# Pipelined prologue: deeper input buffering, normalisation moved to ScalarE, and head pair 0's projection, RoPE and norm bound computed in 512-column pieces

A Trainium2 kernel in raw Bass for eight cores, reviewed for correctness before it was run.

## The reference

~~~python
import numpy as np
import jax
import jax.numpy as jnp
def _softmax(x, axis=-1):
    return jax.nn.softmax(x, axis=axis)
def _gelu(x):
    return jax.nn.gelu(x, approximate=True)
def _silu(x):
    return jax.nn.silu(x)
def _sigmoid(x):
    return jax.nn.sigmoid(x)
def _layernorm(x, axis=-1, eps=1e-5):
    m = jnp.mean(x, axis=axis, keepdims=True)
    v = jnp.var(x, axis=axis, keepdims=True)
    return (x - m) / jnp.sqrt(v + eps)
def _scatter_add(tgt, idx, src, axis=0):
    return tgt.at[idx].add(src)
def _segment_sum(src, seg, n):
    return jax.ops.segment_sum(src, seg, n)
kernel_name = 'mk_recurrent_d1_jaxref_1024_8ab2b6'
def setup_inputs(seed: int = 0):
    np.random.seed(seed)
    _w = jnp.asarray
    def _L0_attn_setup():
        import jax, jax.numpy as jnp
        import numpy as np
        D_MODEL = 1024
        NUM_HEADS = 16
        D_K = D_MODEL // NUM_HEADS
        ROPE_THETA = 10000.0
        def _apply_rope(t):
            S, dk = (t.shape[-2], t.shape[-1])
            inv_freq = 1.0 / ROPE_THETA ** (jnp.arange(0, dk, 2) / dk)
            angles = jnp.outer(jnp.arange(S), inv_freq)
            cos = jnp.repeat(jnp.cos(angles), 2, axis=-1).astype(t.dtype)
            sin = jnp.repeat(jnp.sin(angles), 2, axis=-1).astype(t.dtype)
            t_even = t[..., 0::2]
            t_odd = t[..., 1::2]
            t_rot = jnp.stack([-t_odd, t_even], axis=-1).reshape(t.shape)
            return t * cos + t_rot * sin
        key = jax.random.key(seed)
        kx, kq, kk, kv, ko = jax.random.split(key, 5)
        B, S = (4, 2048)
        std = (2.0 / (D_MODEL + D_MODEL)) ** 0.5
        def w(k):
            return jax.random.truncated_normal(k, -3.0, 3.0, (D_MODEL, D_MODEL), jnp.float32) * std
        return {'x': jax.random.normal(kx, (B, S, D_MODEL), jnp.float32), 'Wq': w(kq), 'Wk': w(kk), 'Wv': w(kv), 'Wo': w(ko)}
    _L0_attn_in = _L0_attn_setup()
    def _L0_ffn_setup():
        import jax, jax.numpy as jnp
        import numpy as np
        B, S, H, F, G = (8, 2048, 1024, 4096, 128)
        EPS = 1e-05
        def _dequant(q, scales, g):
            K, N = q.shape
            w = (q.astype(jnp.float32) - 128.0).reshape(K // g, g, N) * scales[:, None, :]
            return w.reshape(K, N)
        key = jax.random.key(seed)
        ks = jax.random.split(key, 8)
        x = jax.random.normal(ks[0], (B, S, H), dtype=jnp.float32)
        ln_gamma = jnp.ones((H,), jnp.float32)
        ln_beta = jnp.zeros((H,), jnp.float32)
        fc1_q = jax.random.randint(ks[1], (H, F), 0, 256, dtype=jnp.int32)
        fc2_q = jax.random.randint(ks[2], (F, H), 0, 256, dtype=jnp.int32)
        fc1_scales = jax.random.uniform(ks[3], (H // G, F), jnp.float32) * 0.02 + 0.001
        fc2_scales = jax.random.uniform(ks[4], (F // G, H), jnp.float32) * 0.02 + 0.001
        fc1_bias = jax.random.normal(ks[5], (F,), jnp.float32) * 0.02
        fc2_bias = jax.random.normal(ks[6], (H,), jnp.float32) * 0.02
        return {'x': x, 'ln_gamma': ln_gamma, 'ln_beta': ln_beta, 'fc1_q': fc1_q, 'fc1_scales': fc1_scales, 'fc1_bias': fc1_bias, 'fc2_q': fc2_q, 'fc2_scales': fc2_scales, 'fc2_bias': fc2_bias}
    _L0_ffn_in = _L0_ffn_setup()
    _d = {
        "L0_attn_x": _L0_attn_in["x"],
        "L0_attn_Wq": _L0_attn_in["Wq"],
        "L0_attn_Wk": _L0_attn_in["Wk"],
        "L0_attn_Wv": _L0_attn_in["Wv"],
        "L0_attn_Wo": _L0_attn_in["Wo"],
        "L0_ffn_ln_gamma": _L0_ffn_in["ln_gamma"],
        "L0_ffn_ln_beta": _L0_ffn_in["ln_beta"],
        "L0_ffn_fc1_q": _L0_ffn_in["fc1_q"],
        "L0_ffn_fc1_scales": _L0_ffn_in["fc1_scales"],
        "L0_ffn_fc1_bias": _L0_ffn_in["fc1_bias"],
        "L0_ffn_fc2_q": _L0_ffn_in["fc2_q"],
        "L0_ffn_fc2_scales": _L0_ffn_in["fc2_scales"],
        "L0_ffn_fc2_bias": _L0_ffn_in["fc2_bias"],
    }
    _x0 = _d["L0_attn_x"]
    _d["L0_attn_x"] = jax.random.normal(jax.random.fold_in(jax.random.key(seed), 1), (8, 2048, 1024), dtype=_x0.dtype)
    del _x0
    return _d
def reference(L0_attn_x, L0_attn_Wq, L0_attn_Wk, L0_attn_Wv, L0_attn_Wo, L0_ffn_ln_gamma, L0_ffn_ln_beta, L0_ffn_fc1_q, L0_ffn_fc1_scales, L0_ffn_fc1_bias, L0_ffn_fc2_q, L0_ffn_fc2_scales, L0_ffn_fc2_bias):
    def _L0_attn_ref(x, Wq, Wk, Wv, Wo):
        import jax, jax.numpy as jnp
        import numpy as np
        D_MODEL = 1024
        NUM_HEADS = 16
        D_K = D_MODEL // NUM_HEADS
        ROPE_THETA = 10000.0
        def _apply_rope(t):
            S, dk = (t.shape[-2], t.shape[-1])
            inv_freq = 1.0 / ROPE_THETA ** (jnp.arange(0, dk, 2) / dk)
            angles = jnp.outer(jnp.arange(S), inv_freq)
            cos = jnp.repeat(jnp.cos(angles), 2, axis=-1).astype(t.dtype)
            sin = jnp.repeat(jnp.sin(angles), 2, axis=-1).astype(t.dtype)
            t_even = t[..., 0::2]
            t_odd = t[..., 1::2]
            t_rot = jnp.stack([-t_odd, t_even], axis=-1).reshape(t.shape)
            return t * cos + t_rot * sin
        B, S, D = x.shape
        H, dk = (NUM_HEADS, D_K)
        q = jnp.einsum('bsi,io->bso', x, Wq).reshape(B, S, H, dk).swapaxes(1, 2)
        k = jnp.einsum('bsi,io->bso', x, Wk).reshape(B, S, H, dk).swapaxes(1, 2)
        v = jnp.einsum('bsi,io->bso', x, Wv).reshape(B, S, H, dk).swapaxes(1, 2)
        q = _apply_rope(q)
        k = _apply_rope(k)
        scores = jnp.einsum('bhqd,bhkd->bhqk', q, k) / dk ** 0.5
        causal = jnp.tril(jnp.ones((S, S), dtype=bool))
        scores = jnp.where(causal, scores, -jnp.inf)
        attn = jax.nn.softmax(scores, axis=-1)
        out = jnp.einsum('bhqk,bhkd->bhqd', attn, v)
        out = out.swapaxes(1, 2).reshape(B, S, D)
        return jnp.einsum('bsi,io->bso', out, Wo)
    def _L0_ffn_ref(x, ln_gamma, ln_beta, fc1_q, fc1_scales, fc1_bias, fc2_q, fc2_scales, fc2_bias):
        import jax, jax.numpy as jnp
        import numpy as np
        B, S, H, F, G = (8, 2048, 1024, 4096, 128)
        EPS = 1e-05
        def _dequant(q, scales, g):
            K, N = q.shape
            w = (q.astype(jnp.float32) - 128.0).reshape(K // g, g, N) * scales[:, None, :]
            return w.reshape(K, N)
        residual = x
        mu = jnp.mean(x, axis=-1, keepdims=True)
        var = jnp.mean(jnp.square(x - mu), axis=-1, keepdims=True)
        h = (x - mu) * jax.lax.rsqrt(var + EPS) * ln_gamma + ln_beta
        hf = h.reshape(-1, H)
        w1 = _dequant(fc1_q, fc1_scales, G)
        y = hf @ w1 + fc1_bias
        y = jax.nn.silu(y)
        w2 = _dequant(fc2_q, fc2_scales, G)
        z = y @ w2 + fc2_bias
        return residual + 0.5 * z.reshape(residual.shape)
    x = L0_attn_x
    xn = _layernorm(x, axis=-1)
    s = _L0_attn_ref(xn, L0_attn_Wq, L0_attn_Wk, L0_attn_Wv, L0_attn_Wo)
    g = _silu(_L0_ffn_ref(xn, L0_ffn_ln_gamma, L0_ffn_ln_beta, L0_ffn_fc1_q, L0_ffn_fc1_scales, L0_ffn_fc1_bias, L0_ffn_fc2_q, L0_ffn_fc2_scales, L0_ffn_fc2_bias))
    x = x + s * g
    return x
~~~

## The kernel before

This version passed the check below.

Parts that the change does not touch are left out, as marked.

~~~python
import numpy as np
import ml_dtypes
from contextlib import ExitStack
import concourse.bass as bass
import concourse.mybir as mybir
from concourse.bass_utils import run_bass_kernel_spmd
F32 = mybir.dt.float32
BF16 = mybir.dt.bfloat16
I32 = mybir.dt.int32
AF = mybir.ActivationFunctionType
ALU = mybir.AluOpType
AX = mybir.AxisListType
S = 2048
D = 1024
H = 16
DK = 64
F = 4096
NT = S // 128
NCH = D // 128
NFC = F // 128
NP = H // 2
EPS = 1e-5
LN8 = float(np.log(0.125))
BASE = 16896
TOP = 229344
class Eng:
    def __init__(self, sem):
# ... lines 28 to 30 left out
        self.seen = {}
    def do(self, fn):
        self.items.append(fn)
    def tick(self, fn):
        self.n += 1
        self.items.append(lambda e: fn(e).then_inc(self.sem, 1))
        return (self.sem, self.n)
    def wait(self, *toks):
        for tok in toks:
            if tok is None:
# ... lines 41 to 44 left out
            self.seen[sem.num] = v
            self.items.append(lambda e, sem=sem, v=v: e.wait_ge(sem, v))
    def dma(self, slot, out, in_):
        slot.n += 16
        self.items.append(lambda e: e.dma_start(out=out, in_=in_).then_inc(slot.sem, 16))
        return (slot.sem, slot.n)
class Slot:
    def __init__(self, sem):
        self.sem = sem
        self.n = 0
def fap(t, dims, offset=0):
    return bass.AP(t, offset, [[t.shape[1], 128]] + [list(d) for d in dims])
def build_nc():
    nc = bass.Bass("TRN2", target_bir_lowering=False)
    nc.sbuf_base = TOP
    x_d = nc.dram_tensor("x", [S, D], F32, kind="ExternalInput")
    wq_d = nc.dram_tensor("wq", [NP * 128, D], F32, kind="ExternalInput")
    wk_d = nc.dram_tensor("wk", [NP * 128, D], F32, kind="ExternalInput")
    wv_d = nc.dram_tensor("wv", [D, D], F32, kind="ExternalInput")
    wo_d = nc.dram_tensor("wo", [D, D], F32, kind="ExternalInput")
    gam_d = nc.dram_tensor("ln_gamma", [128, NCH], F32, kind="ExternalInput")
    bet_d = nc.dram_tensor("ln_beta", [128, NCH], F32, kind="ExternalInput")
    q1_d = nc.dram_tensor("fc1_q", [NFC * 128, D], I32, kind="ExternalInput")
    s1_d = nc.dram_tensor("fc1_scales", [NFC, D], F32, kind="ExternalInput")
    b1_d = nc.dram_tensor("fc1_bias", [128, NFC], F32, kind="ExternalInput")
    q2_d = nc.dram_tensor("fc2_q", [F, D], I32, kind="ExternalInput")
    s2_d = nc.dram_tensor("fc2_scales", [NFC, D], F32, kind="ExternalInput")
    b2_d = nc.dram_tensor("fc2_bias", [D], F32, kind="ExternalInput")
    ths_d = nc.dram_tensor("ths", [128, S], F32, kind="ExternalInput")
    thc_d = nc.dram_tensor("thc", [128, S], F32, kind="ExternalInput")
    idn_d = nc.dram_tensor("ident", [128, 128], F32, kind="ExternalInput")
    msk_d = nc.dram_tensor("cmask", [128, 128], F32, kind="ExternalInput")
    out_d = nc.dram_tensor("out", [S, D], F32, kind="ExternalOutput")
    y_d = nc.dram_tensor("y_spill", [8 * 128, NFC * 256], BF16, kind="Internal")
    w1_d = nc.dram_tensor("w1_deq", [NFC * 128, D], BF16, kind="Internal")
    w2_d = nc.dram_tensor("w2_deq", [F, D], BF16, kind="Internal")
    g2_d = nc.dram_tensor("g2_row", [16, 128], F32, kind="Internal")
    def at(name, cols, dt, off):
        return nc.alloc_sbuf_tensor_at(name, [128, cols], dt, offset=off).ap().tensor
    pos = [BASE]
    def const(name, cols, dt, size):
        off = pos[0]
        pos[0] += (cols * size + 31) // 32 * 32
        return at(name, cols, dt, off)
    gam = const("gam", NCH, F32, 4)
    bet = const("bet", NCH, F32, 4)
    b1 = const("b1", NFC, F32, 4)
    b2h = const("b2h", D, F32, 4)
    idn = const("idn", 128, BF16, 2)
    idn_f = const("idn_f", 128, F32, 4)
    msk = const("msk", 128, BF16, 2)
    ones64 = const("ones64", 64, BF16, 2)
    hsel = const("hsel", 32, BF16, 2)
    ones_row = const("ones_row", 128, BF16, 2)
    mv = const("mv", 2 * NT, F32, 4)
    bst = const("bst", 24, F32, 4)
    r1 = const("r1", NT, F32, 4)
    lnv = const("lnv", NT, F32, 4)
    g2t = const("g2t", NT, F32, 4)
    g2b = const("g2b", 128, F32, 4)
    eps = const("eps", 1, F32, 4)
    ln8 = const("ln8", 1, F32, 4)
    nm = const("nm", 2, F32, 4)
    nm2 = const("nm2", 4, F32, 4)
    stb = const("stb", 2, BF16, 2)
    negub = const("negub", NP, F32, 4)
    def region(size):
        off = pos[0]
# ... lines 113 to 115 left out
    RA, RB, RC = region(32768), region(32768), region(32768)
    RD = region(16384)
    RE = region(20480)
    RF = region(12288)
    RG = region(18432)
    RH = region(8192)
    RI = region(8192)
    RK = region(20480)
    xn = at("xn", NCH * S, BF16, RA)
    v_tm = at("v_tm", NT * D, BF16, RB)
    o_fm = at("o_fm", NP * S, BF16, RC)
    qb = [[at(f"qk{i}{j}", S, BF16, RD + 8192 * i + 4096 * j) for j in range(2)] for i in range(2)]
    raw = [at(f"raw{j}", S, BF16, RE + 4096 * j) for j in range(2)]
    swp = [at(f"swp{j}", S, BF16, RE + 8192 + 4096 * j) for j in range(2)]
    sq = at("sq", S, BF16, RE + 16384)
    pbuf = [at(f"pb{i}", 1024, BF16, RF + 2048 * i) for i in range(6)]
    linv = [at(f"linv{i}", 512, F32, RG + 2048 * i) for i in range(2)]
    wqk = [[at(f"wqk{i}{j}", 1024, BF16, RH + 4096 * i + 2048 * j) for j in range(2)] for i in range(2)]
    cos_t = at("cos_t", S, BF16, RI)
    sin_t = at("sin_t", S, BF16, RI + 4096)
    dq_at = [(RK, RK + 8192, RK + 16384), (RK + 4096, RK + 12288, RK + 18432), (RG + 4096, RG + 8192, RG + 12288)]
    dqi = [at(f"dqi{i}", 1024, I32, dq_at[i][0]) for i in range(3)]
    dqs = [at(f"dqs{i}", 1024, F32, dq_at[i][1]) for i in range(3)]
    dqo = [at(f"dqo{i}", 1024, BF16, dq_at[i][2]) for i in range(3)]
    xbuf = [at(f"xbuf{i}", D, F32, RK + 4096 * i) for i in range(4)]
    xnb = [at(f"xnb{i}", D, BF16, RK + 16384 + 2048 * i) for i in range(2)]
    wv = [at(f"wv{p}", NCH * 256, BF16, RC + 4096 * (4 + p)) for p in range(4)]
    ths = at("ths_sb", S, F32, RG)
    thc = at("thc_sb", S, F32, RG + 8192)
    g2_rep = at("g2_rep", S, BF16, RI)
    w2a = at("w2a", 16 * D, BF16, RB)
    w2b = at("w2b", 16 * D, BF16, RD)
    w1t = [at(f"w1t{i}", D, BF16, RH + 2048 * i) for i in range(4)]
    yst = [at(f"yst{i}", S, BF16, RF + 4096 * i) for i in range(3)]
    wo = at("wo_sb", NCH * D, BF16, RG)
    ybuf = [at("ybuf0", NFC * 256, BF16, RK), at("ybuf1", NFC * 256, BF16, RA),
            at("ybuf2", NFC * 256, BF16, RA + 16384)]
    xt = [at(f"xt{i}", D, F32, RI + 4096 * i) for i in range(2)]
    tf = [at(f"tf{i}", D, F32, RF + 4096 * i) for i in range(2)]
    with ExitStack() as es:
        def sem(name):
            return es.enter_context(nc.semaphore(name))
        PE, VE, SC, GP, SP = (Eng(sem(n)) for n in ("cPE", "cVE", "cSC", "cGP", "cSP"))
        def slot(name):
            return Slot(sem(name))
        ps = [es.enter_context(nc.psum_tensor(f"ps{i}", [128, 1024], F32)) for i in range(4)]
        fb = [ps[3][:, 0:512], ps[3][:, 512:1024]]
        sl_c, sl_cp, sl_cm = slot("sC"), slot("sCP"), slot("sCM")
        sl_x = [slot(f"sX{i}") for i in range(4)]
        sl_th = slot("sTH")
        sl_wv = [slot(f"sWV{i}") for i in range(4)]
        sl_w = [slot(f"sW{i}") for i in range(2)]
        sl_sw = [slot(f"sSW{i}") for i in range(2)]
        sl_dl = [slot(f"sDL{i}") for i in range(3)]
        sl_ds = [slot(f"sDS{i}") for i in range(3)]
        sl_g, sl_gr = slot("sG"), slot("sGR")
        sl_w1 = [slot(f"sW1{i}") for i in range(4)]
        sl_w2 = slot("sW2")
        sl_wo = slot("sWO")
        sl_ys = [slot(f"sYS{i}") for i in range(3)]
        sl_y = [slot(f"sY{i}") for i in range(3)]
        sl_xt = [slot(f"sXT{i}") for i in range(2)]
        sl_o = [slot(f"sO{i}") for i in range(2)]
        now = [0]
        put_off = []
        heavy = [False]
        def later(n, fn):
            put_off.append((now[0] + n, fn))
        def step():
            now[0] += 1
            heavy[0] = False
            due = [p for p in put_off if p[0] <= now[0]]
            for p in due:
                put_off.remove(p)
            for p in due:
                p[1]()
        t_c = None
        SP.dma(sl_x[0], xbuf[0][:], x_d[0:128, :])
        t_idn = GP.dma(sl_cp, idn[:], idn_d[:])
        t_msk = GP.dma(sl_cm, msk[:], msk_d[:])
        GP.do(lambda e: e.memset(ones64[:], 1.0))
        GP.do(lambda e: e.memset(ones_row[:], 1.0))
        GP.do(lambda e: e.memset(hsel[:], 0.0))
        GP.do(lambda e: e.memset(ln8[:], LN8))
        t_eps = GP.tick(lambda e: e.memset(eps[:], EPS))
        GP.wait(t_eps)
        GP.do(lambda e: e.memset(hsel[0:64, 0:1], 1.0))
        t_gp0 = GP.tick(lambda e: e.memset(hsel[64:128, 1:2], 1.0))
        def load_wqk(m, wait=None):
            GP.wait(wait)
            GP.dma(sl_w[m % 2], wqk[m % 2][0][:], wq_d[128 * m:128 * (m + 1), :])
            return GP.dma(sl_w[m % 2], wqk[m % 2][1][:], wk_d[128 * m:128 * (m + 1), :])
        t_wqk = {0: load_wqk(0)}
        t_x = {0: (sl_x[0].sem, 16)}
        t_xn, t_T, t_ev, t_ag, t_r1 = {}, {}, {}, {}, {}
        def load_x(t):
            if t >= 4:
                SP.wait(t_xn[t - 4])
            t_x[t] = SP.dma(sl_x[t % 4], xbuf[t % 4][:], x_d[128 * t:128 * (t + 1), :])
        def stats(t):
            xb = xbuf[t % 4]
            o = 12 * (t % 2)
            VE.wait(t_x[t])
            VE.do(lambda e: e.bn_stats(bst[:, o:o + 6], xb[:, 0:512]))
            tok = VE.tick(lambda e: e.bn_stats(bst[:, o + 6:o + 12], xb[:, 512:1024]))
            VE.wait(tok)
            t_ag[t] = VE.tick(lambda e: e.bn_aggr(mv[:, 2 * t:2 * t + 2], bst[:, o:o + 12]))
            SC.wait(t_ag[t], t_eps)
            tok = SC.tick(lambda e: e.activation(lnv[:, t:t + 1], mv[:, 2 * t + 1:2 * t + 2], AF.Ln,
                                                 bias=eps[:, 0:1]))
            SC.wait(tok)
            t_r1[t] = SC.tick(lambda e: e.activation(r1[:, t:t + 1], lnv[:, t:t + 1], AF.Exp, scale=-0.5))
        def norm(t):
            xb, xo = xbuf[t % 4], xnb[t % 2]
            VE.wait(t_r1[t], t_T.get(t - 2))
            t_xn[t] = VE.tick(lambda e: e.tensor_scalar(
                xo[:], xb[:], mv[:, 2 * t:2 * t + 1], r1[:, t:t + 1], ALU.subtract, ALU.mult))
        def transp(t):
            xo = xnb[t % 2]
            pt = fb[t % 2].bitcast(BF16)
            PE.wait(t_xn[t], t_idn, t_ev.get(t - 2))
            for fc in range(NCH):
                fn = (lambda fc: lambda e: e.transpose(
                    pt[:, 128 * fc:128 * (fc + 1)], xo[:, 128 * fc:128 * (fc + 1)], idn[:]))(fc)
                if fc < NCH - 1:
                    PE.do(fn)
                else:
                    t_T[t] = PE.tick(fn)
            SC.wait(t_T[t])
            t_ev[t] = SC.tick(lambda e: e.activation(
                fap(xn, [[S, NCH], [1, 128]], offset=128 * t),
                pt.rearrange("p (a b) -> p a b", b=128), AF.Copy))
        f_free = {0: None, 1: None}
        f_next = [0]
        t_raw, t_sq, t_nq, t_swap, t_rope = {}, {}, {}, {}, {}
        t_sqf = [None]
        t_last_s = {}
        t_unit = {}
        t_wv, t_v, t_vmm = {}, {}, {}
        t_nm, t_neg, t_row, t_stb, t_trn = {}, {}, {}, {}, {}
        def take_bank():
            b = f_next[0] % 2
            f_next[0] += 1
            PE.wait(f_free[b])
            return b
        def unit(m, j, tg, bank=None, free=None):
            state = {}
            def one(fc):
                if fc == 0:
                    if bank is None:
                        state["b"] = take_bank()
                        state["p"] = fb[state["b"]]
                    else:
                        PE.wait(free)
                        state["p"] = bank
                    PE.wait(t_wqk[m], t_ev[4 * tg + 3])
                p = state["p"]
                w = wqk[m % 2][j]
                fn = (lambda e: e.matmul(p, w[:, 128 * fc:128 * (fc + 1)],
                                         xn[:, S * fc + 512 * tg:S * fc + 512 * (tg + 1)],
                                         start=(fc == 0), stop=(fc == NCH - 1)))
                if fc < NCH - 1:
                    PE.do(fn)
                    return
                tok = PE.tick(fn)
                t_unit[(m, j, tg)] = tok
                VE.wait(tok, t_rope.get((m - 1, j)))
                t_raw[(m, j, tg)] = VE.tick(lambda e: e.tensor_copy(raw[j][:, 512 * tg:512 * (tg + 1)], p))
                if bank is None:
                    f_free[state["b"]] = t_raw[(m, j, tg)]
                if tg == 3:
                    swap(m, j)
                    square(m, j)
                    later(3, lambda: rope(m, j))
                    if j == 1 and m + 2 < NP:
                        t_wqk[m + 2] = load_wqk(m + 2, tok)
            return [(1.0, (lambda fc: lambda: one(fc))(fc)) for fc in range(NCH)]
        def load_wv(p):
            t_wv[p] = GP.dma(sl_wv[p], fap(wv[p], [[256, NCH], [1, 256]]),
                             bass.AP(wv_d, 256 * p, [[D, 128], [128 * D, NCH], [1, 256]]))
        def v_unit(p, t2, bank=None, free=None):
            state = {}
            def one(u, fc):
                t = 2 * t2 + u
                if (u, fc) == (0, 0):
                    if bank is None:
                        state["b"] = take_bank()
                        state["p"] = fb[state["b"]]
                    else:
                        PE.wait(free)
                        state["p"] = bank
                    PE.wait(t_wv[p], t_ev[2 * t2 + 1])
                z = state["p"]
                fn = (lambda e: e.matmul(
                    z[:, 256 * u:256 * (u + 1)], xn[:, S * fc + 128 * t:S * fc + 128 * (t + 1)],
                    wv[p][:, 256 * fc:256 * (fc + 1)], start=(fc == 0), stop=(fc == NCH - 1)))
                if (u, fc) != (1, NCH - 1):
                    PE.do(fn)
                    return
                tok = PE.tick(fn)
                t_vmm[p] = tok
                VE.wait(tok)
                t_v[(p, t2)] = VE.tick(lambda e: e.tensor_copy(
                    fap(v_tm, [[D, 2], [1, 256]], offset=2 * D * t2 + 256 * p),
                    z.rearrange("p (a b) -> p a b", b=256)))
                if bank is None:
                    f_free[state["b"]] = t_v[(p, t2)]
            return [(0.5, (lambda u, fc: lambda: one(u, fc))(u, fc)) for u in range(2) for fc in range(NCH)]
        def swap(m, j):
            SP.wait(t_raw[(m, j, 3)], t_rope.get((m - 1, j)))
            for a, b in ((0, 32), (32, 0), (64, 96), (96, 64)):
                t_swap[(m, j)] = SP.dma(sl_sw[j], swp[j][a:a + 32, :], raw[j][b:b + 32, :])
        def square(m, j):
            VE.wait(t_raw[(m, j, 3)], t_sqf[0])
            t_sq[(m, j)] = VE.tick(lambda e: e.tensor_mul(sq[:], raw[j][:], raw[j][:]))
        def norm_mm(m, j):
            b = take_bank()
            PE.wait(t_sq[(m, j)], t_gp0)
            for tg in range(4):
                fn = (lambda tg: lambda e: e.matmul(
                    ps[3][32 * tg:32 * (tg + 1), 512 * b:512 * (b + 1)], hsel[:],
                    sq[:, 512 * tg:512 * (tg + 1)], start=True, stop=True,
                    tile_position=(0, 32 * tg), skip_group_check=True))(tg)
                if tg < 3:
                    PE.do(fn)
                else:
                    tok = PE.tick(fn)
            t_sqf[0] = tok
            VE.wait(tok)
            if j == 0:
                VE.wait(t_trn.get(m - 1))
            t_nm[(m, j)] = VE.tick(lambda e: e.reduce_max(nm[:, j:j + 1], fb[b], axis=AX.X))
            f_free[b] = t_nm[(m, j)]
        def bound_rows(m):
            b = take_bank()
            PE.wait(t_nm[(m, 0)], t_nm[(m, 1)], t_c)
            PE.do(lambda e: e.transpose(ps[3][0:1, 512 * b:512 * b + 128], nm[:, 0:1], idn_f[:]))
            tok = PE.tick(lambda e: e.transpose(ps[3][0:1, 512 * b + 128:512 * b + 256], nm[:, 1:2], idn_f[:]))
            t_trn[m] = tok
            VE.wait(tok)
            tok = VE.tick(lambda e: e.reduce_max(
                nm2[0:1, 0:2], ps[3][0:1, 512 * b:512 * b + 256].rearrange("p (a b) -> p a b", b=128), axis=AX.X))
            f_free[b] = tok
            VE.wait(tok)
            tok = VE.tick(lambda e: e.tensor_scalar(
                nm2[0:1, 2:3], nm2[0:1, 0:1], nm2[0:1, 1:2], 1e-18, ALU.mult, ALU.max))
            SC.wait(tok, t_gp0)
            tok = SC.tick(lambda e: e.activation(nm2[0:1, 3:4], nm2[0:1, 2:3], AF.Ln))
            SC.wait(tok)
            tok = SC.tick(lambda e: e.activation(nm2[0:1, 2:3], nm2[0:1, 3:4], AF.Exp, scale=0.5,
                                                 bias=ln8[0:1, 0:1]))
            VE.wait(tok)
            t_stb[m] = VE.tick(lambda e: e.tensor_scalar(
                stb[0:1, 0:1], nm2[0:1, 2:3], 1.0, -1.0, ALU.add, ALU.mult))
        def bound_bc(m):
            b = take_bank()
            PE.wait(t_stb[m])
            tok = PE.tick(lambda e: e.matmul(fb[b][:, 0:1], ones_row[0:1, :], stb[0:1, 0:1], start=True, stop=True))
            VE.wait(tok)
            t_neg[m] = VE.tick(lambda e: e.tensor_copy(negub[:, m:m + 1], fb[b][:, 0:1]))
            f_free[b] = t_neg[m]
        def rope(m, j):
            def by_sin():
                heavy[0] = True
                VE.wait(t_swap[(m, j)], t_cos)
                VE.do(lambda e: e.tensor_mul(swp[j][:], swp[j][:], sin_t[:]))
            def by_cos():
                heavy[0] = True
                tok = VE.tick(lambda e: e.tensor_mul(raw[j][:], raw[j][:], cos_t[:]))
                later(max(1, 7 + 20 * (m - 1) - now[0]), lambda: add(tok))
            def add(tok):
                heavy[0] = True
                VE.wait(tok, t_last_s.get(m - 2))
                t_rope[(m, j)] = VE.tick(lambda e: e.tensor_add(qb[m % 2][j][:], raw[j][:], swp[j][:]))
            by_sin()
            later(1, by_cos)
        for t in range(1, 4):
            load_x(t)
        load_c = [(idn_f, idn_d[:]), (gam, gam_d[:]), (bet, bet_d[:]), (b1, b1_d[:]),
                  (b2h, bass.AP(b2_d, 0, [[0, 128], [1, D]]))]
        t_cos = None
        stats(0)
        for t in range(NT):
            if t + 1 < NT:
                stats(t + 1)
            norm(t)
            if t + 4 < NT:
                load_x(t + 4)
            transp(t)
            if t == 2:
                GP.wait(t_x[3])
                load_wv(0)
            if t == 11:
                for dst, src in load_c:
                    t_c = SP.dma(sl_c, dst[:], src)
                SP.dma(sl_th, thc[:], thc_d[:])
                t_th = SP.dma(sl_th, ths[:], ths_d[:])
            if t % 4 == 3:
                tg = t // 4
                def first_qk(j):
                    for _, fn in unit(0, j, tg, bank=ps[2][:, 512 * j:512 * (j + 1)], free=t_raw.get((0, j, tg - 1))):
                        fn()
                first_qk(0)
                for k in range(2):
                    t2 = 2 * tg + k
                    for _, fn in v_unit(0, t2, bank=ps[k][:, 0:512], free=t_v.get((0, t2 - 2))):
                        fn()
                if tg == 3:
                    for b in range(2):
                        f_free[b] = t_ev[NT - 2 + b]
                    norm_mm(0, 0)
                first_qk(1)
        t_g2t = [None]
        def g2_chain():
            VE.wait(t_c, t_r1[NT - 1])
            tok = VE.tick(lambda e: e.tensor_mul(g2t[:], r1[:], r1[:]))
            VE.wait(tok)
            tok = VE.tick(lambda e: e.tensor_mul(g2t[:], g2t[:], fap(mv, [[2, NT]], offset=1)))
            SC.wait(tok)
            tok = SC.tick(lambda e: e.activation(lnv[:], g2t[:], AF.Ln, bias=eps[:, 0:1]))
            SC.wait(tok)
            tok = SC.tick(lambda e: e.activation(g2t[:], lnv[:], AF.Exp, scale=-0.5))
            t_g2t[0] = tok
            VE.do(lambda e: e.tensor_scalar_mul(b2h[:], b2h[:], 0.5))
        def g2_row():
            b = take_bank()
            PE.wait(t_g2t[0], t_c)
            tok = PE.tick(lambda e: e.transpose(ps[3][0:16, 512 * b:512 * b + 128], g2t[:, 0:16], idn_f[:]))
            VE.wait(tok)
            tok = VE.tick(lambda e: e.tensor_copy(g2b[0:16, :], ps[3][0:16, 512 * b:512 * b + 128]))
            f_free[b] = tok
            SP.wait(tok)
            t_row[0] = SP.dma(sl_g, g2_d[:], g2b[0:16, :])
        g2_chain()
        SC.wait(t_th)
        SC.do(lambda e: e.activation(cos_t[:], thc[:], AF.Sin))
        t_cos = SC.tick(lambda e: e.activation(sin_t[:], ths[:], AF.Sin))
        GP.wait(t_x[NT - 1])
        load_wv(1)
        t_wqk[1] = load_wqk(1)
        for p in range(2, 4):
            load_wv(p)
        order = [("v", 1, range(0, 2)), ("q", 1, None), ("q", 2, None), ("v", 1, range(2, 8)), ("q", 3, None), ("q", 4, None),
                 ("v", 2, range(8)), ("q", 5, None), ("q", 6, None), ("v", 3, range(8)), ("q", 7, None)]
        extra = [(4.0, (1.0, lambda: norm_mm(0, 1))),
                 (9.0, (0.2, lambda: bound_rows(0))), (17.0, (0.1, lambda: bound_bc(0))),
                 (26.0, (0.1, lambda: g2_row()))]
        units = []
        at_pos = 0.0
        for what, m, part in order:
            if what == "q":
                extra.append((at_pos + 38, (1.0, (lambda m: lambda: norm_mm(m, 0))(m))))
                extra.append((at_pos + 70, (1.0, (lambda m: lambda: norm_mm(m, 1))(m))))
                extra.append((at_pos + 76, (0.2, (lambda m: lambda: bound_rows(m))(m))))
                extra.append((at_pos + 84, (0.1, (lambda m: lambda: bound_bc(m))(m))))
                for j in range(2):
                    for tg in range(4):
                        units += unit(m, j, tg)
            else:
                for t2 in part:
                    units += v_unit(m, t2)
            at_pos += 64 if what == "q" else 8 * len(part)
        fill = []
        at_pos = 0.0
        while units or extra:
            if extra and (extra[0][0] <= at_pos or not units):
                if extra[0][0] > at_pos:
                    fill.append((1.0, lambda: None))
                    at_pos += 1.0
                else:
                    fill.append(extra.pop(0)[1])
            else:
                fill.append(units.pop(0))
                at_pos += fill[-1][0]
        filled = [0.0]
        def fill_to(target):
            while fill and filled[0] + 0.5 * fill[0][0] <= target:
                cost, fn = fill.pop(0)
                filled[0] += cost
                fn()
        total = sum(c for c, _ in fill)
        lead = 33.0
        fill_to(15.0)
        for _ in range(6):
            step()
        fill_to(lead)
        jobs = [(0, c) for c in range(NFC)] + [(1, c) for c in range(NFC)]
        n_att = 48
        t_dl, t_dv, t_ds = {}, {}, {}
        on_set = {}
        t_free0 = [t_xn[NT - 1], t_T[NT - 1], t_T[NT - 2], t_cos]
        def dq_set(k):
            return k % 3 if k < n_att else k % 2
        def dq_load(k):
            w, c = jobs[k]
            qd, sd = ((q1_d, s1_d), (q2_d, s2_d))[w]
            i = dq_set(k)
            if i in on_set:
                SP.wait(t_dv[on_set[i]])
            else:
                SP.wait(*t_free0)
            on_set[i] = k
            SP.dma(sl_dl[i], dqi[i][:], qd[128 * c:128 * (c + 1), :])
            t_dl[k] = SP.dma(sl_dl[i], dqs[i][:], bass.AP(sd, c * D, [[0, 128], [1, D]]))
        t_dso = {}
        def dq_do(k, dst=None):
            i = dq_set(k)
            out = dqo[i][:] if dst is None else dst
            VE.wait(t_dl[k], *t_free0)
            if dst is None:
                VE.wait(t_dso.get(i))
            t_dv[k] = VE.tick(lambda e: e.scalar_tensor_tensor(
                out, dqi[i][:], -128.0, dqs[i][:], ALU.add, ALU.mult))
        def dq_store(k):
            w, c = jobs[k]
            i = dq_set(k)
            SP.wait(t_dv[k])
            t_ds[k] = SP.dma(sl_ds[i], (w1_d, w2_d)[w][128 * c:128 * (c + 1), :], dqo[i][:])
            t_dso[i] = t_ds[k]
        def dq_next(k):
# ... lines 536 to 548 left out
        def scores(m, qg, kt):
# ... lines 550 to 553 left out
            qa, ka = qb[m % 2]
            PE.wait(t_rope[(m, 0)], t_rope[(m, 1)], t_exp_bank[half])
            if m == 0 and kt < 2:
                PE.wait(t_v[(0, 6)], t_v[(0, 7)])
            for jj in range(2):
                r = 64 * jj
# ... lines 560 to 569 left out
        def probs(m, qg, kt, tok):
# ... lines 571 to 577 left out
            p = pbuf[u]
            SC.wait(tok, t_neg[m], t_pfree.get(u))
            tok = SC.tick(lambda e: e.activation(
                fap(p, [[512, 2], [1, n]], offset=off), fap(z, [[512, 2], [1, n]], offset=off),
# ... lines 582 to 584 left out
        def mask(m, qg, kt):
# ... lines 586 to 588 left out
            t_p[(m, qg, kt)] = VE.tick(lambda e: e.tensor_mul(
                fap(p, [[512, 2], [1, 128]], offset=off), fap(p, [[512, 2], [1, 128]], offset=off),
                fap(msk, [[0, 2], [1, 128]])))
        def values(m, qg, c):
            K = 4 * qg + 4
            PE.wait(t_v[(m // 2, c)])
            for what in range(2):
                for kt in (2 * c, 2 * c + 1):
                    off = max(0, 128 * (kt - 4 * qg))
                    p = pbuf[slot_of[(m, qg, kt)]]
                    PE.wait(t_p[(m, qg, kt)])
                    if kt == 0:
                        PE.wait(t_bank[what])
                    for jj in range(2):
                        at_v = 1024 * kt + 64 * (2 * m + jj)
                        w = v_tm[:, at_v:at_v + 64] if what == 0 else ones64[:]
                        fn = (lambda what, jj, kt, p, off, w: lambda e: e.matmul(
                            ps[2][64 * jj:64 * (jj + 1), 512 * what + off:512 * (what + 1)], w,
                            p[:, 512 * jj + off:512 * (jj + 1)], start=(kt == 0), stop=(kt == K - 1),
                            tile_position=(0, 64 * jj), skip_group_check=True))(what, jj, kt, p, off, w)
                        if (what, kt, jj) == (1, 2 * c + 1, 1):
                            tok = PE.tick(fn)
                        else:
                            PE.do(fn)
            for kt in (2 * c, 2 * c + 1):
                t_pfree[slot_of[(m, qg, kt)]] = tok
            if 2 * c + 2 == K:
                group_end(m, qg, tok)
        def group_end(m, qg, tok):
            g = 4 * m + qg
            i = g % 2
            SC.wait(tok, t_o.get(g - 2))
            t_bank[1] = SC.tick(lambda e: e.activation(linv[i][:], ps[2][:, 512:1024], AF.Ln))
            SC.wait(t_bank[1])
            t_li = SC.tick(lambda e: e.activation(linv[i][:], linv[i][:], AF.Exp, scale=-1.0))
            def scale():
                VE.wait(t_li)
                if m >= 4:
                    VE.wait(t_vmm[m - 4])
                t_o[g] = VE.tick(lambda e: e.tensor_mul(
                    o_fm[:, S * m + 512 * qg:S * m + 512 * (qg + 1)], ps[2][:, 0:512], linv[i][:]))
                t_bank[0] = t_o[g]
            at_next.append(scale)
        kinds = []
        for m in range(NP):
            for qg in range(4):
                for c in range(2 * qg + 2):
                    w = 1.8 if c == 2 * qg + 1 else 3.0 if c == 2 * qg else 3.2
                    kinds.append((m, qg, c, w + (5.5 if c == 0 else 0.5 if c == 1 else 0.0)))
        last_fill = 20 * (NP - 1) - 7
        weight = sum(k[3] for k in kinds[:last_fill])
        t_h = {}
        t_g2 = [None]
        def load_g2():
            GP.wait(t_row[0], t_rope[(NP - 1, 1)])
            t_g2[0] = GP.dma(sl_gr, g2_rep[:], bass.AP(g2_d, 0, [[0, 128], [1, S]]))
        def make_h(fc):
            VE.wait(t_g2[0], t_c, t_unit[(NP - 1, 1, 3)])
            tok = VE.tick(lambda e: e.tensor_mul(xn[:, S * fc:S * (fc + 1)], xn[:, S * fc:S * (fc + 1)], g2_rep[:]))
            VE.wait(tok)
            t_h[fc] = VE.tick(lambda e: e.tensor_scalar(
                xn[:, S * fc:S * (fc + 1)], xn[:, S * fc:S * (fc + 1)], gam[:, fc:fc + 1], bet[:, fc:fc + 1],
                ALU.mult, ALU.add))
        t_w1, t_c1 = {}, {}
        def load_w1(f):
            if f < 4:
                SP.wait(t_unit[(NP - 1, 1, 3)])
            else:
                SP.wait(t_c1[f - 4])
            if f < 3:
                SP.wait(t_ds[NFC - 1], t_ds[NFC - 2], t_ds[NFC - 3])
            t_w1[f] = SP.dma(sl_w1[f % 4], w1t[f % 4][:], w1_d[128 * f:128 * (f + 1), :])
        for k in range(3):
            dq_load(k)
# ... lines 663 to 717 left out
        for f in range(NFC):
# ... lines 719 to 737 left out
            for tg in range(4):
# ... lines 739 to 744 left out
                for fc in range(NCH):
# ... lines 746 to 753 left out
                    else:
                        tok = PE.tick(fn)
                SC.wait(tok, t_ys.get(f - 3), t_c)
                if f < 3:
                    SC.wait(t_att)
                t_ring[k] = SC.tick((lambda k, f, tg: lambda e: e.activation(
                    yst[f % 3][:, 512 * tg:512 * (tg + 1)], ring[k], AF.Silu, bias=b1[:, f:f + 1]))(k, f, tg))
# ... lines 761 to 776 left out
        def load_xt(t):
            SP.wait(t_fin.get(t - 2), t_h[NCH - 1])
            t_xt[t] = SP.dma(sl_xt[t % 2], xt[t % 2][:], x_d[128 * t:128 * (t + 1), :])
        def out_proj(t):
            z = ps[2 - 2 * (t % 2)]
            PE.wait(t_wo, t_o[31], t_s_free.get(t - 2), t_bank[0], t_bank[1], t_ring[2], t_ring[3], t_ring[0], t_ring[1])
            for hf in range(2):
                for fc in range(NCH):
# ... lines 785 to 792 left out
        def fc2(t):
            g, i = t // 2, (t // 2) % 3
            z = ps[3 - 2 * (t % 2)]
            sp = ps[2 - 2 * (t % 2)]
            PE.wait(t_y[g], t_w2, t_dv[len(jobs) - 1], t_z_free.get(t - 2), f_free[0], f_free[1])
            u = t % 2
            xx, ff = xt[u], tf[u]
            VE.wait(t_xt[t], t_o_out.get(t - 2), t_ys[NFC - 1], t_ys[NFC - 2], t_ys[NFC - 3])
            tok = VE.tick(lambda e: e.tensor_scalar(ff[:], xx[:], mv[:, 2 * t:2 * t + 1], r1[:, t:t + 1],
                                                    ALU.subtract, ALU.mult))
            VE.wait(tok)
            t_tf = VE.tick(lambda e: e.tensor_add(ff[:], ff[:], b2h[:]))
            for hf in range(2):
# ... lines 806 to 821 left out
                t_z_free[t] = tok
                SC.wait(tok)
                t_g = SC.tick((lambda lo, hi: lambda e: e.activation(ff[:, lo:hi], ff[:, lo:hi], AF.Silu))(lo, hi))
                VE.wait(t_g, t_sd[t])
# ... lines 826 to 839 left out
        for t in range(NT):
# ... lines 841 to 845 left out
            if t % 2 == 1 and t // 2 + 3 < 8:
                load_y(t // 2 + 3)
        SP.wait(t_o_out[NT - 2], t_o_out[NT - 1])
        with nc.Block("main_block") as blk:
            blk.sync(lambda e: [f(e) for f in SP.items])
# ... lines 851 to 855 left out
_CONST_CACHE = {}
def _constants():
# ... lines 858 to 866 left out
    _CONST_CACHE.update(
        ths=np.concatenate([-s, s, -s, s], axis=0),
        thc=np.tile(wrap(ang + np.pi / 2), (4, 1)),
# ... lines 870 to 904 left out
~~~

## The change

The prologue becomes a software pipeline. Input tiles go through eight buffers, four of them borrowed from the not yet used attention-output region, and the normalisation runs on ScalarE as a scale-and-bias activation instead of on VectorE.
Head pair 0's Q/K projection, half swap, squares and RoPE are done for each group of four token tiles while later tiles are still being normalised, with PSUM evacuations put off by one step so that engines do not stall on each other. The squared K projection gets its own buffer, and the two norm matmuls for pair 0 are now both in the attention filler list. Attention can then start sooner after the last tile.

~~~diff
--- before.py
+++ after.py
@@ -99,8 +99,9 @@
     mv = const("mv", 2 * NT, F32, 4)
     bst = const("bst", 24, F32, 4)
     r1 = const("r1", NT, F32, 4)
     lnv = const("lnv", NT, F32, 4)
+    nb = const("nb", NT, F32, 4)
     g2t = const("g2t", NT, F32, 4)
     g2b = const("g2b", 128, F32, 4)
     eps = const("eps", 1, F32, 4)
     ln8 = const("ln8", 1, F32, 4)
@@ -136,9 +137,11 @@
     dq_at = [(RK, RK + 8192, RK + 16384), (RK + 4096, RK + 12288, RK + 18432), (RG + 4096, RG + 8192, RG + 12288)]
     dqi = [at(f"dqi{i}", 1024, I32, dq_at[i][0]) for i in range(3)]
     dqs = [at(f"dqs{i}", 1024, F32, dq_at[i][1]) for i in range(3)]
     dqo = [at(f"dqo{i}", 1024, BF16, dq_at[i][2]) for i in range(3)]
-    xbuf = [at(f"xbuf{i}", D, F32, RK + 4096 * i) for i in range(4)]
+    xbuf = ([at(f"xbuf{i}", D, F32, RK + 4096 * i) for i in range(4)]
+            + [at(f"xbuf{i + 4}", D, F32, RC + 4096 * i) for i in range(4)])
+    sqb = at("sqb", S, BF16, RF)
     xnb = [at(f"xnb{i}", D, BF16, RK + 16384 + 2048 * i) for i in range(2)]
     wv = [at(f"wv{p}", NCH * 256, BF16, RC + 4096 * (4 + p)) for p in range(4)]
     ths = at("ths_sb", S, F32, RG)
     thc = at("thc_sb", S, F32, RG + 8192)
@@ -160,9 +163,10 @@
             return Slot(sem(name))
         ps = [es.enter_context(nc.psum_tensor(f"ps{i}", [128, 1024], F32)) for i in range(4)]
         fb = [ps[3][:, 0:512], ps[3][:, 512:1024]]
         sl_c, sl_cp, sl_cm = slot("sC"), slot("sCP"), slot("sCM")
-        sl_x = [slot(f"sX{i}") for i in range(4)]
+        sl_x = [slot(f"sX{i}") for i in range(8)]
+        sl_s0 = [slot(f"sS0{i}") for i in range(4)]
         sl_th = slot("sTH")
         sl_wv = [slot(f"sWV{i}") for i in range(4)]
         sl_w = [slot(f"sW{i}") for i in range(2)]
         sl_sw = [slot(f"sSW{i}") for i in range(2)]
@@ -208,13 +212,13 @@
         t_wqk = {0: load_wqk(0)}
         t_x = {0: (sl_x[0].sem, 16)}
         t_xn, t_T, t_ev, t_ag, t_r1 = {}, {}, {}, {}, {}
         def load_x(t):
-            if t >= 4:
-                SP.wait(t_xn[t - 4])
-            t_x[t] = SP.dma(sl_x[t % 4], xbuf[t % 4][:], x_d[128 * t:128 * (t + 1), :])
+            if t >= 8:
+                SP.wait(t_xn[t - 8])
+            t_x[t] = SP.dma(sl_x[t % 8], xbuf[t % 8][:], x_d[128 * t:128 * (t + 1), :])
         def stats(t):
-            xb = xbuf[t % 4]
+            xb = xbuf[t % 8]
             o = 12 * (t % 2)
             VE.wait(t_x[t])
             VE.do(lambda e: e.bn_stats(bst[:, o:o + 6], xb[:, 0:512]))
             tok = VE.tick(lambda e: e.bn_stats(bst[:, o + 6:o + 12], xb[:, 512:1024]))
@@ -225,12 +229,15 @@
                                                  bias=eps[:, 0:1]))
             SC.wait(tok)
             t_r1[t] = SC.tick(lambda e: e.activation(r1[:, t:t + 1], lnv[:, t:t + 1], AF.Exp, scale=-0.5))
         def norm(t):
-            xb, xo = xbuf[t % 4], xnb[t % 2]
-            VE.wait(t_r1[t], t_T.get(t - 2))
-            t_xn[t] = VE.tick(lambda e: e.tensor_scalar(
-                xo[:], xb[:], mv[:, 2 * t:2 * t + 1], r1[:, t:t + 1], ALU.subtract, ALU.mult))
+            xb, xo = xbuf[t % 8], xnb[t % 2]
+            VE.wait(t_r1[t])
+            tok = VE.tick(lambda e: e.tensor_scalar(
+                nb[:, t:t + 1], mv[:, 2 * t:2 * t + 1], r1[:, t:t + 1], -1.0, ALU.mult, ALU.mult))
+            SC.wait(tok, t_T.get(t - 2))
+            t_xn[t] = SC.tick(lambda e: e.activation(
+                xo[:], xb[:], AF.Identity, bias=nb[:, t:t + 1], scale=r1[:, t:t + 1]))
         def transp(t):
             xo = xnb[t % 2]
             pt = fb[t % 2].bitcast(BF16)
             PE.wait(t_xn[t], t_idn, t_ev.get(t - 2))
@@ -240,8 +247,10 @@
                 if fc < NCH - 1:
                     PE.do(fn)
                 else:
                     t_T[t] = PE.tick(fn)
+        def to_xn(t):
+            pt = fb[t % 2].bitcast(BF16)
             SC.wait(t_T[t])
             t_ev[t] = SC.tick(lambda e: e.activation(
                 fap(xn, [[S, NCH], [1, 128]], offset=128 * t),
                 pt.rearrange("p (a b) -> p a b", b=128), AF.Copy))
@@ -292,9 +301,9 @@
             return [(1.0, (lambda fc: lambda: one(fc))(fc)) for fc in range(NCH)]
         def load_wv(p):
             t_wv[p] = GP.dma(sl_wv[p], fap(wv[p], [[256, NCH], [1, 256]]),
                              bass.AP(wv_d, 256 * p, [[D, 128], [128 * D, NCH], [1, 256]]))
-        def v_unit(p, t2, bank=None, free=None):
+        def v_unit(p, t2, bank=None, free=None, put=None):
             state = {}
             def one(u, fc):
                 t = 2 * t2 + u
                 if (u, fc) == (0, 0):
@@ -313,14 +322,19 @@
                     PE.do(fn)
                     return
                 tok = PE.tick(fn)
                 t_vmm[p] = tok
-                VE.wait(tok)
-                t_v[(p, t2)] = VE.tick(lambda e: e.tensor_copy(
-                    fap(v_tm, [[D, 2], [1, 256]], offset=2 * D * t2 + 256 * p),
-                    z.rearrange("p (a b) -> p a b", b=256)))
-                if bank is None:
-                    f_free[state["b"]] = t_v[(p, t2)]
+                def out():
+                    VE.wait(tok)
+                    t_v[(p, t2)] = VE.tick(lambda e: e.tensor_copy(
+                        fap(v_tm, [[D, 2], [1, 256]], offset=2 * D * t2 + 256 * p),
+                        z.rearrange("p (a b) -> p a b", b=256)))
+                    if bank is None:
+                        f_free[state["b"]] = t_v[(p, t2)]
+                if put is None:
+                    out()
+                else:
+                    put(out)
             return [(0.5, (lambda u, fc: lambda: one(u, fc))(u, fc)) for u in range(2) for fc in range(NCH)]
         def swap(m, j):
             SP.wait(t_raw[(m, j, 3)], t_rope.get((m - 1, j)))
             for a, b in ((0, 32), (32, 0), (64, 96), (96, 64)):
@@ -329,19 +343,21 @@
             VE.wait(t_raw[(m, j, 3)], t_sqf[0])
             t_sq[(m, j)] = VE.tick(lambda e: e.tensor_mul(sq[:], raw[j][:], raw[j][:]))
         def norm_mm(m, j):
             b = take_bank()
+            src = sqb if (m, j) == (0, 1) else sq
             PE.wait(t_sq[(m, j)], t_gp0)
             for tg in range(4):
                 fn = (lambda tg: lambda e: e.matmul(
                     ps[3][32 * tg:32 * (tg + 1), 512 * b:512 * (b + 1)], hsel[:],
-                    sq[:, 512 * tg:512 * (tg + 1)], start=True, stop=True,
+                    src[:, 512 * tg:512 * (tg + 1)], start=True, stop=True,
                     tile_position=(0, 32 * tg), skip_group_check=True))(tg)
                 if tg < 3:
                     PE.do(fn)
                 else:
                     tok = PE.tick(fn)
-            t_sqf[0] = tok
+            if src is sq:
+                t_sqf[0] = tok
             VE.wait(tok)
             if j == 0:
                 VE.wait(t_trn.get(m - 1))
             t_nm[(m, j)] = VE.tick(lambda e: e.reduce_max(nm[:, j:j + 1], fb[b], axis=AX.X))
@@ -381,51 +397,106 @@
                 VE.do(lambda e: e.tensor_mul(swp[j][:], swp[j][:], sin_t[:]))
             def by_cos():
                 heavy[0] = True
                 tok = VE.tick(lambda e: e.tensor_mul(raw[j][:], raw[j][:], cos_t[:]))
-                later(max(1, 7 + 20 * (m - 1) - now[0]), lambda: add(tok))
+                later(max(1, 1 + 20 * (m - 1) - now[0]), lambda: add(tok))
             def add(tok):
                 heavy[0] = True
                 VE.wait(tok, t_last_s.get(m - 2))
                 t_rope[(m, j)] = VE.tick(lambda e: e.tensor_add(qb[m % 2][j][:], raw[j][:], swp[j][:]))
             by_sin()
             later(1, by_cos)
-        for t in range(1, 4):
+        for t in range(1, 8):
             load_x(t)
         load_c = [(idn_f, idn_d[:]), (gam, gam_d[:]), (bet, bet_d[:]), (b1, b1_d[:]),
                   (b2h, bass.AP(b2_d, 0, [[0, 128], [1, D]]))]
         t_cos = None
-        stats(0)
-        for t in range(NT):
-            if t + 1 < NT:
-                stats(t + 1)
-            norm(t)
-            if t + 4 < NT:
-                load_x(t + 4)
-            transp(t)
+        t_c = None
+        t_s0 = {}
+        def qk0(j, tg):
+            p = ps[2][:, 512 * j:512 * (j + 1)]
+            PE.wait(t_wqk[0], t_ev[4 * tg + 3], t_raw.get((0, j, tg - 1)))
+            for fc in range(NCH):
+                fn = (lambda fc: lambda e: e.matmul(
+                    p, wqk[0][j][:, 128 * fc:128 * (fc + 1)], xn[:, S * fc + 512 * tg:S * fc + 512 * (tg + 1)],
+                    start=(fc == 0), stop=(fc == NCH - 1)))(fc)
+                if fc < NCH - 1:
+                    PE.do(fn)
+                else:
+                    tok = PE.tick(fn)
+            t_unit[(0, j, tg)] = tok
+        def raw0(j, tg):
+            VE.wait(t_unit[(0, j, tg)])
+            t_raw[(0, j, tg)] = VE.tick(lambda e: e.tensor_copy(
+                raw[j][:, 512 * tg:512 * (tg + 1)], ps[2][:, 512 * j:512 * (j + 1)]))
+            SP.wait(t_raw[(0, j, tg)])
+            for a, b in ((0, 32), (32, 0), (64, 96), (96, 64)):
+                t_s0[tg] = SP.dma(sl_s0[tg], swp[j][a:a + 32, 512 * tg:512 * (tg + 1)],
+                                  raw[j][b:b + 32, 512 * tg:512 * (tg + 1)])
+        def rope0(tg):
+            lo, hi = 512 * tg, 512 * (tg + 1)
+            for j in range(2):
+                dst = (sq, sqb)[j]
+                VE.wait(t_raw[(0, j, tg)])
+                t_sq[(0, j)] = VE.tick((lambda j, dst: lambda e: e.tensor_mul(
+                    dst[:, lo:hi], raw[j][:, lo:hi], raw[j][:, lo:hi]))(j, dst))
+            VE.wait(t_s0[tg], t_cos)
+            toks = []
+            for j in range(2):
+                VE.do((lambda j: lambda e: e.tensor_mul(swp[j][:, lo:hi], swp[j][:, lo:hi], sin_t[:, lo:hi]))(j))
+                toks.append(VE.tick((lambda j: lambda e: e.tensor_mul(
+                    raw[j][:, lo:hi], raw[j][:, lo:hi], cos_t[:, lo:hi]))(j)))
+            for j in range(2):
+                VE.wait(toks[j])
+                t_rope[(0, j)] = VE.tick((lambda j: lambda e: e.tensor_add(
+                    qb[0][j][:, lo:hi], raw[j][:, lo:hi], swp[j][:, lo:hi]))(j))
+        def v0(t2, put):
+            for _, fn in v_unit(0, t2, bank=ps[t2 % 2][:, 0:512], free=t_v.get((0, t2 - 2)), put=put):
+                fn()
+        for t in range(NT + 2):
+            step()
+            if t < NT:
+                stats(t)
+            if 1 <= t <= NT:
+                norm(t - 1)
+                transp(t - 1)
+            if t >= 2:
+                to_xn(t - 2)
+            if 7 < t + 1 < NT:
+                load_x(t + 1)
             if t == 2:
                 GP.wait(t_x[3])
                 load_wv(0)
-            if t == 11:
+            if t == 8:
+                SP.dma(sl_th, thc[:], thc_d[:])
+                t_th = SP.dma(sl_th, ths[:], ths_d[:])
+            if t == 12:
+                SC.wait(t_th)
+                SC.do(lambda e: e.activation(cos_t[:], thc[:], AF.Sin))
+                t_cos = SC.tick(lambda e: e.activation(sin_t[:], ths[:], AF.Sin))
                 for dst, src in load_c:
                     t_c = SP.dma(sl_c, dst[:], src)
-                SP.dma(sl_th, thc[:], thc_d[:])
-                t_th = SP.dma(sl_th, ths[:], ths_d[:])
-            if t % 4 == 3:
-                tg = t // 4
-                def first_qk(j):
-                    for _, fn in unit(0, j, tg, bank=ps[2][:, 512 * j:512 * (j + 1)], free=t_raw.get((0, j, tg - 1))):
-                        fn()
-                first_qk(0)
-                for k in range(2):
-                    t2 = 2 * tg + k
-                    for _, fn in v_unit(0, t2, bank=ps[k][:, 0:512], free=t_v.get((0, t2 - 2))):
-                        fn()
-                if tg == 3:
-                    for b in range(2):
-                        f_free[b] = t_ev[NT - 2 + b]
-                    norm_mm(0, 0)
-                first_qk(1)
+            tg, k = divmod(t - 5, 4)
+            if 0 <= tg < 3:
+                if k < 2:
+                    qk0(k, tg)
+                    later(1, (lambda k, tg: lambda: raw0(k, tg))(k, tg))
+                else:
+                    v0(2 * tg + k - 2, lambda out: later(1, out))
+                if k == 3:
+                    later(2 if tg > 0 else 5, (lambda tg: lambda: rope0(tg))(tg))
+        while put_off:
+            step()
+        for j in range(2):
+            qk0(j, 3)
+        for k in range(2):
+            v0(6 + k, lambda out: later(1, out))
+        for j in range(2):
+            raw0(j, 3)
+        step()
+        for b in range(2):
+            f_free[b] = t_ev[NT - 2 + b]
+        now[0] = 0
         t_g2t = [None]
         def g2_chain():
             VE.wait(t_c, t_r1[NT - 1])
             tok = VE.tick(lambda e: e.tensor_mul(g2t[:], r1[:], r1[:]))
@@ -446,21 +517,19 @@
             f_free[b] = tok
             SP.wait(tok)
             t_row[0] = SP.dma(sl_g, g2_d[:], g2b[0:16, :])
         g2_chain()
-        SC.wait(t_th)
-        SC.do(lambda e: e.activation(cos_t[:], thc[:], AF.Sin))
-        t_cos = SC.tick(lambda e: e.activation(sin_t[:], ths[:], AF.Sin))
         GP.wait(t_x[NT - 1])
         load_wv(1)
         t_wqk[1] = load_wqk(1)
+        t_wqk[2] = load_wqk(2, t_unit[(0, 1, 3)])
         for p in range(2, 4):
             load_wv(p)
         order = [("v", 1, range(0, 2)), ("q", 1, None), ("q", 2, None), ("v", 1, range(2, 8)), ("q", 3, None), ("q", 4, None),
                  ("v", 2, range(8)), ("q", 5, None), ("q", 6, None), ("v", 3, range(8)), ("q", 7, None)]
-        extra = [(4.0, (1.0, lambda: norm_mm(0, 1))),
-                 (9.0, (0.2, lambda: bound_rows(0))), (17.0, (0.1, lambda: bound_bc(0))),
-                 (26.0, (0.1, lambda: g2_row()))]
+        extra = [(8.0, (1.0, lambda: norm_mm(0, 0))), (16.0, (1.0, lambda: norm_mm(0, 1))),
+                 (24.0, (0.2, lambda: bound_rows(0))), (32.0, (0.1, lambda: bound_bc(0))),
+                 (40.0, (0.1, lambda: g2_row()))]
         units = []
         at_pos = 0.0
         for what, m, part in order:
             if what == "q":
@@ -493,12 +562,11 @@
                 cost, fn = fill.pop(0)
                 filled[0] += cost
                 fn()
         total = sum(c for c, _ in fill)
-        lead = 33.0
-        fill_to(15.0)
-        for _ in range(6):
-            step()
+        lead = 36.0
+        fill_to(8.0)
+        rope0(3)
         fill_to(lead)
         jobs = [(0, c) for c in range(NFC)] + [(1, c) for c in range(NFC)]
         n_att = 48
         t_dl, t_dv, t_ds = {}, {}, {}
@@ -622,8 +690,9 @@
             SC.wait(t_bank[1])
             t_li = SC.tick(lambda e: e.activation(linv[i][:], linv[i][:], AF.Exp, scale=-1.0))
             def scale():
                 VE.wait(t_li)
+                VE.wait(t_xn[NT - 1])
                 if m >= 4:
                     VE.wait(t_vmm[m - 4])
                 t_o[g] = VE.tick(lambda e: e.tensor_mul(
                     o_fm[:, S * m + 512 * qg:S * m + 512 * (qg + 1)], ps[2][:, 0:512], linv[i][:]))
~~~

## The check

The check is the build for the chip, then a run in the instruction-level simulator with its race detector on. The run must end, and the outputs must be finite and agree with the reference within bounds. The ways it can end:

A. it passes
B. a data race: two accesses to the same memory (SBUF, PSUM or DRAM) that nothing orders, a PSUM bank conflict among them
C. a semaphore race: a wait that different increments can meet, or an increment or clear that is not ordered with a wait and can change what the wait sees
D. deadlock or hang: instructions wait on each other for ever, whether the build finds the cycle, the simulator stops, or the run times out
E. NaN or inf turns up in an output or on the way
F. wrong values: finite, but they differ from the reference by more than the check allows
G. a read of memory that was never written or still holds another tile's data, or an access out of bounds
H. the build refuses the kernel: no space, an operand or instruction that the hardware rules do not allow, or a check of the builder such as low-precision accumulation
I. the chip stops the program with an error

## The review, before the run

**Space.** `nb` adds 64 bytes to the constants. They now end at 16896 + 6944 = 23840, and the regions add 202752, giving 226592 against `TOP` 229344. Eight more semaphores bring the visible count to about 53.

**Deadlock.** Every token passed to `wait` is created by an earlier emitted tick or DMA, so emission order is a valid execution order. What remains is a token missing or still `None` at emission.
- `step()` opens each trip, so `now` is t+1.
- `rope0(0)` is queued at t=8 with delay 5 and runs at t=13, after `t_cos` is set at t=12. `rope0(1)` runs at t=14 and `rope0(2)` in `while put_off`.
- `qk0(k, tg)` first runs at t=5+4tg, after `to_xn(4*tg+3)` in the same trip.
- `v0(t2)` takes `t_v[(0, t2-2)]`, which its delayed `out` has already set; t2=7 uses the token set at t=17.

**xbuf, eight slots.** `SP.wait(t_xn[t - 8])` now waits on a ScalarE tick. That activation waited for the `nb` tick, which VectorE issues after both `bn_stats` reads, so both readers are covered. The DMA's arrival reaches ScalarE through the same tick, and so does `r1`, since VectorE waited on `t_r1[t]`.

**xnb and the transpose banks.** `SC.wait(tok, t_T.get(t - 2))` protects `xnb`. `transp(t)` waits on `t_ev[t-2]`, set one trip earlier by `to_xn`.

**Aliases.**
- `xbuf4..7` fill RC to RC+16384, under `o_fm` for m<4. `scale` waits on `t_xn[NT - 1]`. `wv` starts at RC+16384, so it is clear.
- `sqb` lies under `pbuf[0]` and `pbuf[1]`. The first `probs` waits on `t_neg[0]`, which descends from `norm_mm(0, 1)`, the only reader of `sqb`.
- `t_free0` still covers RK and RG, with `t_xn[15]` now on ScalarE.

**PSUM.** `ps[2]` gives one bank to each j, guarded by `t_raw.get((0, j, tg - 1))`. `ps[0]` and `ps[1]` are guarded by `free` and later by `PE.wait(t_v[(0, 6)], t_v[(0, 7)])`. The `ps[3]` banks are handed over through `f_free[b] = t_ev[NT - 2 + b]`.

**Swap semaphores.** Each `sl_s0[tg]` receives 8 DMAs, 128 in all. `rope0` waits on the last token, so both j have landed before `raw` is overwritten. `swap(1, j)` and the first `raw` copy for m=1 both find `t_rope[(0, j)]`, because `rope0(3)` is emitted before any `unit(1, …)`.

**Filler list.** `fill_to(8.0)` stops exactly before `norm_mm(0, 0)` (8.0 + 0.5 > 8.0), so `rope0(3)` sets the final `t_sq` first. By position 32, 34.3 units are filled, so `bound_bc(0)` is emitted before lead 36 and `t_neg[0]` exists. `t_sqf` is updated only for `sq`, which is right. For pairs 1 to 7, moving `lead` from 33 to 36 offsets the extra norm matmul, so deadlines stay within about a chunk of before. The RoPE delay changes from 7 to 1, matching the six removed steps and `now[0] = 0`.

**Weights.** `load_wqk(2, t_unit[(0, 1, 3)])` replaces the load that `unit(0, 1, 3)` used to issue; the last reader of `wqk[0]` is covered.

**Numerics.** x·r − μ·r is fp32 before the bf16 cast. Squares are taken before the cosine multiply, so the bound still uses the unrotated values. All four pieces of `sq` and `sqb` are written before they are read.

**Least trusted.** In `rope0` the square reads `raw[j][:, lo:hi]` and a later VectorE op overwrites it with `raw*cos`, with no wait on `t_sq`. This is write-after-read on one in-order engine. The Trainium skill's VectorE page says the next op does not start until the previous pipeline has emptied, and its measured hazard is read-after-write, which the code guards with `VE.wait(toks[j])`. It should be safe unless the detector demands a semaphore here. The hidden attention loop could also depend on the absolute value of `now`.

A 74%, B 11%, C 2%, D 3%, E 1%, F 3%, G 2%, H 3%, I 1%

Forecast: A

## The result

The version passed the check. It also gave the right result on a Trainium2 chip.

## An earlier try

An earlier version of this change read memory that it had not written, or went out of bounds:

~~~text
RuntimeError: Attempt to read data for sbuf tensor sin_t_91 (id: 54) accessed memory that's uninitialized
~~~

From that version to this one:

~~~diff
--- before.py
+++ after.py
@@ -477,19 +477,19 @@
                     t_c = SP.dma(sl_c, dst[:], src)
             tg, k = divmod(t - 5, 4)
             if 0 <= tg < 3:
                 if k < 2:
                     qk0(k, tg)
                     later(1, (lambda k, tg: lambda: raw0(k, tg))(k, tg))
                 else:
                     v0(2 * tg + k - 2, lambda out: later(1, out))
                 if k == 3:
-                    later(2 if tg > 0 else 4, (lambda tg: lambda: rope0(tg))(tg))
+                    later(2 if tg > 0 else 5, (lambda tg: lambda: rope0(tg))(tg))
         while put_off:
             step()
         for j in range(2):
             qk0(j, 3)
         for k in range(2):
             v0(6 + k, lambda out: later(1, out))
         for j in range(2):
             raw0(j, 3)
         step()
~~~

## Why

**The step count decides.** The one place that a run shows to be fragile is the delay of the first `rope0`. `step()` opens each trip of `for t in range(NT + 2)`, so `now` is t + 1 inside trip t, and a put-off call runs at the top of a trip before the trip's own body.

For `tg, k = divmod(t - 5, 4)`, the pair (0, 3) falls in trip t = 8, where `now` is 9. With delay 5 the call is due at 14, so it runs at the top of trip 13. `t_cos` is assigned in the body of trip 12, so `VE.wait(t_s0[tg], t_cos)` gets a real token, ordered after both `Sin` activations on ScalarE.

The earlier try had delay 4. Its call was due at 13, at the top of trip 12, one body too early. `t_cos` was still the `None` set before the loop, and `wait` has a branch `if tok is None:`. Its body is left out, but the build went on and the simulator then reported `sin_t_91` uninitialised. This fits a wait that vanished. The multiply by `sin_t` is also the first of the two table reads in `rope0`. Only that number changed between the two versions.

The other pieces have slack: `rope0(1)` is due at 15 (trip 14), `rope0(2)` at 19 (in `while put_off`), and `rope0(3)` is called directly after `fill_to(8.0)`.

**`fill_to(8.0)`.** The first `v_unit` fills exactly 8.0. `norm_mm(0, 0)` costs 1.0 and needs 8.0 + 0.5 <= 8.0, so it stays behind `rope0(3)`, which writes the last 512 columns of `sq` and replaces `t_sq[(0, 0)]`. With a target of 8.5 or a little more, `norm_mm` would have taken the token of `rope0(2)` and read the last 512 columns of `sq` before they were written: VectorE would reach the squares of `rope0(3)` only after its wait for that matmul. Not run.

**Input buffers.** The last reader of `xbuf` is now ScalarE. `SP.wait(t_xn[t - 8])` names the ScalarE tick, and that activation waited for `tok`, which VectorE issues after its `bn_stats`. One token therefore covers both readers. A token from the VectorE `nb` op alone would let the DMA overwrite a tile that ScalarE still reads. Not run.

**Borrowed output region.** `xbuf4` to `xbuf7` share RC with `o_fm` for m below 4. `scale` has `VE.wait(t_xn[NT - 1])`. The wait on `t_li` just before it is on the same ScalarE semaphore at a later count, so it already implies this order; the added line states the dependency rather than creating it.

**Half swap in pieces.** All eight DMAs of one tg raise `sl_s0[tg]`, 128 in total, and `rope0` waits for the last token. The Q and K swaps have then both read `raw` before `raw[j]` is overwritten by the cosine product. Waiting for 64 would not show that any particular DMA had landed. Not run.

**`sqb` under the probability buffers.** `sqb` occupies the bytes of `pbuf[0]` and `pbuf[1]`. The activation in `probs` waits on `t_neg[m]`, and `t_neg[0]` descends from `t_nm[(0, 1)]` through `bound_rows` and `bound_bc`. `bound_bc(0)` is emitted at a fill count of 34.3, inside `lead = 36.0`, so the token exists.

**Not settled.** Most of the attention loop is left out, so its use of `now` and the deadlines of later pairs rest on the reported runs alone. Nothing shown says whether the version is faster.

## On a chip

Nothing shown says whether the race detector checks same-engine hazards such as `rope0` overwriting `raw` after the square with no wait; the Trainium skill's VectorE page ("VectorE: DVE Perf Modes") measures stale same-engine read-after-write on silicon, and the code waits for that case with `VE.wait(toks[j])`. For the write-after-read, the code puts at least two other VectorE ops between the square and the overwrite. The reported correct result on a Trainium2 chip agrees with this, though it is no proof for every timing.

## The review in hindsight

The forecast was right. The deciding step was to narrow the risk to "a token missing or still `None` at emission" and then count trips: "`rope0(0)` is queued at t=8 with delay 5 and runs at t=13, after `t_cos` is set at t=12". That is exactly the count on which the earlier try failed by one. The review did not remark that the margin there was a single trip, and named another place as the least trusted.

Its reasoning at that other place has a small gap. It says the next VectorE op does not start until the pipeline has emptied, but the same skill page adds that an op which is not held starts earlier. In `rope0` itself, for j = 0 the second square and the first sine product lie between the read and the overwrite, and for j = 1 three ops do, but neither that distance nor the page's read-after-write measurement shows that this write-after-read is ordered.

## What to carry to other kernels

When a scheduler puts off closures by a number of steps, work out the step in which each one runs and compare it with where every token it reads is assigned; a call at the top of a trip precedes that trip's body. If `wait` skips `None`, a call that runs before a token is assigned loses that ordering, and the build need not report it; the earlier try with `sin_t` fits this. When work moves to another engine, check that the token which frees its input buffer covers that engine's reads as well as every other reader's.
